# Linear attention and ternary-weight feed-forward, with residuals and layer norms

A Trainium2 kernel in Tile, and a series of changes to it. Each change is traced through the code, then its result is given.

Sixteen blocks of 512 rows (two per batch) pass through a main loop of 18 iterations: block i is projected, exponentiated and summed into a per-batch state, and block i - 2 is read out by `attend`. The generator `norm`, advanced by `more`, adds the attention result to `xs`, computes the layer-norm factors and queues one scalar activation per tile in `applies`. The generator `ffn_slots`, advanced by one early `next(slots)`, by `slot` and then by the tail loop, runs the feed-forward part's 128 slots: `enter`, `hidden`, `turn`, `product` and `outputs`. Tiles share slots by tag; tag `y` of pool `big` holds first the attention results and later the hidden rows of odd blocks. `tc.manual_schedule()` is entered before the loop, so each engine gets its work in code order, and tracked tile accesses supply the waits between engines.

## The reference

~~~python
import numpy as np
import jax
import jax.numpy as jnp
def _softmax(x, axis=-1):
    return jax.nn.softmax(x, axis=axis)
def _gelu(x):
    return jax.nn.gelu(x, approximate=True)
def _silu(x):
    return jax.nn.silu(x)
def _sigmoid(x):
    return jax.nn.sigmoid(x)
def _layernorm(x, axis=-1, eps=1e-05):
    m = jnp.mean(x, axis=axis, keepdims=True)
    v = jnp.var(x, axis=axis, keepdims=True)
    return (x - m) / jnp.sqrt(v + eps)
def _scatter_add(tgt, idx, src, axis=0):
    return tgt.at[idx].add(src)
def _segment_sum(src, seg, n):
    return jax.ops.segment_sum(src, seg, n)
kernel_name = 'mk_seq_postln_d1_jaxref_r4_7253f3'
def setup_inputs(seed: int=0):
    np.random.seed(seed)
    _w = jnp.asarray
    def _L0_attn_setup():
        import jax, jax.numpy as jnp
        import numpy as np
        B, N, C, H = (4, 2048, 256, 16)
        D = C // H
        EPS = 1e-05
        key = jax.random.key(seed)
        ks = jax.random.split(key, 10)
        s = 1.0 / np.sqrt(C)
        return {'x': jax.random.normal(ks[0], (B, N, C), jnp.float32), 'Wq': jax.random.uniform(ks[1], (C, C), jnp.float32, -s, s), 'bq': jax.random.uniform(ks[2], (C,), jnp.float32, -s, s), 'Wk': jax.random.uniform(ks[3], (C, C), jnp.float32, -s, s), 'bk': jax.random.uniform(ks[4], (C,), jnp.float32, -s, s), 'Wv': jax.random.uniform(ks[5], (C, C), jnp.float32, -s, s), 'bv': jax.random.uniform(ks[6], (C,), jnp.float32, -s, s), 'Wo': jax.random.uniform(ks[7], (C, C), jnp.float32, -s, s), 'bo': jax.random.uniform(ks[8], (C,), jnp.float32, -s, s), 'ln_g': jnp.ones((C,), jnp.float32), 'ln_b': jnp.zeros((C,), jnp.float32)}
    _L0_attn_in = _L0_attn_setup()
    def _L0_ffn_setup():
        import jax, jax.numpy as jnp
        import numpy as np
        LN_EPS = 1e-05
        def layer_norm(x, g, b):
            mu = jnp.mean(x, axis=-1, keepdims=True)
            var = jnp.mean(jnp.square(x - mu), axis=-1, keepdims=True)
            return (x - mu) * jax.lax.rsqrt(var + LN_EPS) * g + b
        def ternary_quant(w):
            scale = 1.0 / jnp.clip(jnp.mean(jnp.abs(w)), 1e-05)
            wq = jnp.clip(jnp.round(w * scale), -1.0, 1.0) / scale
            return w + jax.lax.stop_gradient(wq - w)
        key = jax.random.key(seed)
        ks = jax.random.split(key, 3)
        dim, hidden = (256, 1024)
        B, S = (8, 256)
        x = jax.random.normal(ks[0], (B, S, dim), dtype=jnp.float32)
        w1 = jax.random.normal(ks[1], (hidden, dim), dtype=jnp.float32) * 0.02
        w2 = jax.random.normal(ks[2], (dim, hidden), dtype=jnp.float32) * 0.02
        return {'x': x, 'ln1_g': jnp.ones((dim,), jnp.float32), 'ln1_b': jnp.zeros((dim,), jnp.float32), 'w1': w1, 'b1': jnp.zeros((hidden,), jnp.float32), 'ln2_g': jnp.ones((hidden,), jnp.float32), 'ln2_b': jnp.zeros((hidden,), jnp.float32), 'w2': w2, 'b2': jnp.zeros((dim,), jnp.float32)}
    _L0_ffn_in = _L0_ffn_setup()
    _d = {'L0_attn_x': _L0_attn_in['x'], 'L0_attn_Wq': _L0_attn_in['Wq'], 'L0_attn_bq': _L0_attn_in['bq'], 'L0_attn_Wk': _L0_attn_in['Wk'], 'L0_attn_bk': _L0_attn_in['bk'], 'L0_attn_Wv': _L0_attn_in['Wv'], 'L0_attn_bv': _L0_attn_in['bv'], 'L0_attn_Wo': _L0_attn_in['Wo'], 'L0_attn_bo': _L0_attn_in['bo'], 'L0_attn_ln_g': _L0_attn_in['ln_g'], 'L0_attn_ln_b': _L0_attn_in['ln_b'], 'L0_ffn_ln1_g': _L0_ffn_in['ln1_g'], 'L0_ffn_ln1_b': _L0_ffn_in['ln1_b'], 'L0_ffn_w1': _L0_ffn_in['w1'], 'L0_ffn_b1': _L0_ffn_in['b1'], 'L0_ffn_ln2_g': _L0_ffn_in['ln2_g'], 'L0_ffn_ln2_b': _L0_ffn_in['ln2_b'], 'L0_ffn_w2': _L0_ffn_in['w2'], 'L0_ffn_b2': _L0_ffn_in['b2']}
    _x0 = _d['L0_attn_x']
    _d['L0_attn_x'] = jax.random.normal(jax.random.fold_in(jax.random.key(seed), 1), (8, 1024, 256), dtype=_x0.dtype)
    del _x0
    return _d
def reference(L0_attn_x, L0_attn_Wq, L0_attn_bq, L0_attn_Wk, L0_attn_bk, L0_attn_Wv, L0_attn_bv, L0_attn_Wo, L0_attn_bo, L0_attn_ln_g, L0_attn_ln_b, L0_ffn_ln1_g, L0_ffn_ln1_b, L0_ffn_w1, L0_ffn_b1, L0_ffn_ln2_g, L0_ffn_ln2_b, L0_ffn_w2, L0_ffn_b2):
    def _L0_attn_ref(x, Wq, bq, Wk, bk, Wv, bv, Wo, bo, ln_g, ln_b):
        import jax, jax.numpy as jnp
        import numpy as np
        B, N, C, H = (4, 2048, 256, 16)
        D = C // H
        EPS = 1e-05
        b, n, c = x.shape
        q = x @ Wq.T + bq
        k = x @ Wk.T + bk
        v = x @ Wv.T + bv
        split = lambda z: z.reshape(b, n, H, D).transpose(0, 2, 1, 3)
        q, k, v = (split(q), split(k), split(v))
        q = jax.nn.softmax(q, axis=-1)
        k = jax.nn.softmax(k, axis=-2)
        state = jnp.einsum('bhnd,bhne->bhde', k, v)
        out = jnp.einsum('bhnd,bhde->bhne', q, state)
        out = out.transpose(0, 2, 1, 3).reshape(b, n, c)
        mu = out.mean(-1, keepdims=True)
        var = out.var(-1, keepdims=True)
        out = (out - mu) * jax.lax.rsqrt(var + EPS) * ln_g + ln_b
        return out @ Wo.T + bo
    def _L0_ffn_ref(x, ln1_g, ln1_b, w1, b1, ln2_g, ln2_b, w2, b2):
        import jax, jax.numpy as jnp
        import numpy as np
        LN_EPS = 1e-05
        def layer_norm(x, g, b):
            mu = jnp.mean(x, axis=-1, keepdims=True)
            var = jnp.mean(jnp.square(x - mu), axis=-1, keepdims=True)
            return (x - mu) * jax.lax.rsqrt(var + LN_EPS) * g + b
        def ternary_quant(w):
            scale = 1.0 / jnp.clip(jnp.mean(jnp.abs(w)), 1e-05)
            wq = jnp.clip(jnp.round(w * scale), -1.0, 1.0) / scale
            return w + jax.lax.stop_gradient(wq - w)
        h = layer_norm(x, ln1_g, ln1_b)
        h = jnp.einsum('bsd,hd->bsh', h, ternary_quant(w1)) + b1
        h = jax.nn.gelu(h, approximate=False)
        h = layer_norm(h, ln2_g, ln2_b)
        out = jnp.einsum('bsh,dh->bsd', h, ternary_quant(w2)) + b2
        return out
    x = L0_attn_x
    x = _layernorm(x + _L0_attn_ref(x, L0_attn_Wq, L0_attn_bq, L0_attn_Wk, L0_attn_bk, L0_attn_Wv, L0_attn_bv, L0_attn_Wo, L0_attn_bo, L0_attn_ln_g, L0_attn_ln_b), axis=-1)
    x = _layernorm(x + _L0_ffn_ref(x, L0_ffn_ln1_g, L0_ffn_ln1_b, L0_ffn_w1, L0_ffn_b1, L0_ffn_ln2_g, L0_ffn_ln2_b, L0_ffn_w2, L0_ffn_b2), axis=-1)
    return x
_drawn_inputs = setup_inputs
def setup_inputs(seed=0):
    import zlib
    import numpy as np
    out = dict(_drawn_inputs(seed))
    spreads = {'L0_attn_ln_g': (1.0, 0.2),
     'L0_attn_ln_b': (0.0, 0.1),
     'L0_ffn_ln1_g': (1.0, 0.2),
     'L0_ffn_ln1_b': (0.0, 0.1),
     'L0_ffn_b1': (0.0, 0.1),
     'L0_ffn_ln2_g': (1.0, 0.2),
     'L0_ffn_ln2_b': (0.0, 0.1),
     'L0_ffn_b2': (0.0, 0.1)}
    factors = {'L0_attn_bq': 8.0, 'L0_attn_bk': 8.0}
    for name, (base, spread) in spreads.items():
        noise = np.random.default_rng([zlib.crc32(name.encode()), seed]).standard_normal(out[name].shape)
        drawn = base * np.exp(spread * noise) if base else spread * noise
        out[name] = jnp.asarray(drawn.astype(out[name].dtype))
    for name, factor in factors.items():
        out[name] = (out[name] * factor).astype(out[name].dtype)
    return out
~~~

## The kernel

This version passes the check below.

~~~python
from contextlib import ExitStack
import concourse.bass as bass
import concourse.tile as tile
from concourse import mybir
from concourse.masks import make_identity
from concourse._compat import with_exitstack
F32 = mybir.dt.float32
I32 = mybir.dt.int32
F32R = mybir.dt.float32r
AF = mybir.ActivationFunctionType
ALU = mybir.AluOpType
AX = mybir.AxisListType
P = 128
EPS = 1e-5
ROUND = 12582912.0
RSQRT_SEED = float(0x5F3759DF)
@with_exitstack
def attn_ffn_postln_kernel(
    ctx: ExitStack,
    tc: tile.TileContext,
    x: bass.AP,
    wqkv: bass.AP,
    wo: bass.AP,
    w1: bass.AP,
    w2: bass.AP,
    rows: bass.AP,
    cols: bass.AP,
    out: bass.AP,
):
    nc = tc.nc
    B, N, C = x.shape
    HID = w1.shape[1]
    D = 16
    H = C // D
    KC = C // P
    HC = HID // P
    NT = N // P
    G = 4
    NB = NT // G
    TB = G * P
    const = ctx.enter_context(tc.tile_pool(name="const", bufs=1))
    xpool = ctx.enter_context(tc.tile_pool(name="xpool", bufs=1))
    small = ctx.enter_context(tc.tile_pool(name="small", bufs=4))
    big = ctx.enter_context(tc.tile_pool(name="big", bufs=1))
    ps = ctx.enter_context(tc.tile_pool(name="ps", bufs=2, space=bass.MemoryType.PSUM))
    wqkv_sb = const.tile([P, KC, 3 * C], F32, name="wqkv_sb")
    wo_sb = const.tile([P, KC, C], F32, name="wo_sb")
    t1 = const.tile([P, KC, HID], F32R, name="t1")
    t2 = const.tile([P, HC, C], F32R, name="t2")
    rows_sb = const.tile([P, 3, C], F32, name="rows_sb")
    cols_sb = const.tile([P, cols.shape[1]], F32, name="cols_sb")
    xs = [xpool.tile([P, NT, C], F32, tag=f"x{b}", name=f"x{b}") for b in range(B)]
    x0 = x[0].rearrange("(p t) c -> p t c", p=P)
    w3 = wqkv.rearrange("(k p) o -> p k o", p=P)
    bkv = const.tile([P, 2 * KC], F32, name="bkv")
    nc.sync.dma_start(xs[0][:, 0:G, :], x0[:, 0:G, :])
    nc.scalar.dma_start(wqkv_sb[:, :, C : 2 * C], w3[:, :, C : 2 * C])
    with nc.allow_non_contiguous_dma("two vectors of 256"):
        nc.gpsimd.dma_start(bkv, rows[C : 3 * C].rearrange("(i p) -> p i", p=P))
    nc.scalar.dma_start(wqkv_sb[:, :, 0:C], w3[:, :, 0:C])
    nc.gpsimd.dma_start(rows_sb[:, 0, :], rows[0:C].partition_broadcast(P))
    nc.sync.dma_start(xs[0][:, G:NT, :], x0[:, G:NT, :])
    nc.scalar.dma_start(cols_sb, cols)
    nc.scalar.dma_start(wo_sb, wo.rearrange("(k p) o -> p k o", p=P))
    nc.scalar.dma_start(wqkv_sb[:, :, 2 * C :], w3[:, :, 2 * C :])
    nc.gpsimd.dma_start(
        rows_sb[:, 1:3, :].rearrange("p a c -> p (a c)"),
        rows[3 * C : 5 * C].partition_broadcast(P),
    )
    for b in range(1, B):
        nc.sync.dma_start(xs[b], x[b].rearrange("(p t) c -> p t c", p=P))
    bq_b, bo_b, b2_b = rows_sb[:, 0, :], rows_sb[:, 1, :], rows_sb[:, 2, :]
    ln_g, ln_b = cols_sb[:, 0:2], cols_sb[:, 2:4]
    ln1_g, ln1_b = cols_sb[:, 4:6], cols_sb[:, 6:8]
    ln2_g, ln2_b = cols_sb[:, 8:16], cols_sb[:, 16:24]
    ident = const.tile([P, P], F32, name="ident")
    make_identity(nc, ident)
    ones = const.tile([P, P], F32, name="ones")
    nc.vector.memset(ones, 1.0)
    mask = const.tile([P, P], F32, name="mask")
    nc.gpsimd.memset(mask, 1.0)
    mask3 = mask.rearrange("p (h d) -> p h d", d=D)
    nc.gpsimd.affine_select(
        out=mask3, in_=mask3, compare_op=ALU.is_ge, fill=0.0, base=0,
        pattern=[[-D, P // D], [0, D]], channel_multiplier=1,
    )
    nc.gpsimd.affine_select(
        out=mask3, in_=mask3, compare_op=ALU.is_ge, fill=0.0, base=D - 1,
        pattern=[[D, P // D], [0, D]], channel_multiplier=-1,
    )
    def finish_all(steps):
        while True:
            try:
                next(steps)
            except StopIteration as end:
                return end.value
    def rsqrt(v, name):
        n = v.shape[1]
        y = small.tile([P, 2 * NT], F32, tag="ny", name=f"ny_{name}")[:, :n]
        t = small.tile([P, 2 * NT], F32, tag="nt", name=f"nt_{name}")[:, :n]
        yi = y.bitcast(I32)
        nc.vector.tensor_scalar(yi, v.bitcast(I32), 1, None, ALU.logical_shift_right)
        yield
        nc.vector.tensor_scalar(yi, yi, -1.0, RSQRT_SEED, ALU.mult, ALU.add)
        for step in range(3):
            yield
            nc.vector.tensor_tensor(t, y, y, ALU.mult)
            yield
            nc.vector.scalar_tensor_tensor(t, t, -0.5, v, ALU.mult, ALU.mult)
            yield
            nc.vector.scalar_tensor_tensor(y, t, 1.5, y, ALU.add, ALU.mult)
        return y
    gs1 = const.tile([P, KC], F32, name="gs1")
    inv2 = const.tile([P, 1], F32, name="inv2")
    brow = const.tile([P, HID], F32R, name="brow")
    ones_r = const.tile([P, P], F32R, name="ones_r")
    g2sum = const.tile([P, C], F32, name="g2sum")
    bout = const.tile([P, C], F32, name="bout")
    nc.vector.memset(ones_r.bitcast(F32), 1.0)
    def quantise(w, t_sb, inv, name):
        t_all = t_sb.rearrange("p a b -> p (a b)")
        n = t_all.shape[1]
        o = min(w.shape[1], 512)
        def pieces(what):
            for k in range(w.shape[0] // P):
                for c in range(0, w.shape[1], o):
                    piece = big.tile([P, TB], F32, tag="hA", bufs=4, name=f"{what}_{name}_{k}_{c}")
                    nc.sync.dma_start(piece[:, :o], w[k * P : (k + 1) * P, c : c + o])
                    yield k * w.shape[1] + c, piece[:, :o]
        def ahead(it):
            last = next(it)
            for piece in it:
                yield last
                last = piece
            yield last
        part = small.tile([P, 8], F32, tag="part", name=f"part_{name}")
        for i, piece in ahead(pieces("wm")):
            yield
            nc.vector.tensor_reduce(
                part[:, i // o : i // o + 1], piece, AX.X, ALU.add, apply_absolute_value=True
            )
        yield
        one = small.tile([P, 1], F32, tag="one", name=f"one_{name}")
        nc.vector.tensor_reduce(one, part[:, : n // o], AX.X, ALU.add)
        yield
        total = ps.tile([P, TB], F32, tag="tp", bufs=2, name=f"total_{name}")
        nc.tensor.matmul(total[:, 0:1], ones, one, start=True, stop=True)
        mean = small.tile([P, 1], F32, tag="mean", name=f"mean_{name}")
        nc.vector.tensor_scalar(mean, total[:, 0:1], 1.0 / (P * n), 1e-5, ALU.mult, ALU.max)
        scale = small.tile([P, 1], F32, tag="scale", name=f"scale_{name}")
        nc.vector.reciprocal(scale, mean)
        nc.vector.reciprocal(inv, scale)
        for i, piece in ahead(pieces("wq")):
            yield
            nc.vector.tensor_scalar(piece, piece, scale, 1.0, ALU.mult, ALU.min)
            nc.vector.tensor_scalar(piece, piece, -1.0, ROUND, ALU.max, ALU.add)
            nc.vector.tensor_scalar(t_all[:, i : i + o], piece, ROUND, None, ALU.subtract)
    def spread(made, cols, vec, name):
        if not made:
            made.append(big.tile([P, HC, P], F32, tag="h0", bufs=2, name=f"col_{name}"))
        for j in cols:
            nc.vector.tensor_scalar(made[0][:, j, :], ones, vec[:, j : j + 1], None, ALU.mult)
        return made[0]
    def prepare1():
        inv1 = const.tile([P, 1], F32, name="inv1")
        yield from quantise(w1, t1, inv1, "w1")
        nc.vector.tensor_scalar(gs1, ln1_g, inv1, None, ALU.mult)
        sel = const.tile([P, 1], F32, name="sel")
        nc.vector.tensor_tensor(sel, ident[:, 0:1], ident[:, 1:2], ALU.subtract)
        for j in range(0, HID, 512):
            yield
            b1_b = big.tile([P, TB], F32, tag="hA", bufs=4, name=f"b1_{j}")
            nc.sync.dma_start(
                b1_b, rows[5 * C + j : 5 * C + j + TB].partition_broadcast(P)
            )
            col = spread([], range(KC), ln1_b, f"1_{j}")
            yield
            pb = ps.tile([P, TB], F32, tag="tp", bufs=2, name=f"pb_{j}")
            for k in range(KC):
                nc.tensor.matmul(
                    pb, col[:, k, :], t1[:, k, j : j + 512].bitcast(F32),
                    start=(k == 0), stop=(k == KC - 1),
                )
            full = b1_b
            nc.vector.scalar_tensor_tensor(full, pb, inv1, b1_b, ALU.mult, ALU.add)
            yield
            hi = big.tile([P, TB], F32R, tag="hA", bufs=4, name=f"hi_{j}")
            nc.vector.tensor_copy(hi, full)
            nc.vector.tensor_scalar(full, full, ident[:, 1:2], None, ALU.mult)
            nc.vector.scalar_tensor_tensor(
                brow[:, j : j + 512], hi.bitcast(F32), sel, full, ALU.mult, ALU.add
            )
    def prepare2():
        yield from quantise(w2, t2, inv2, "w2")
        for i, vec in enumerate((ln2_g, ln2_b)):
            made = []
            for j in range(0, HC, 2):
                yield
                col = spread(made, (j, j + 1), vec, f"2_{i}")
            yield
            pg = ps.tile([P, TB], F32, tag="tp", bufs=2, name=f"ps2_{i}")
            for j in range(HC):
                nc.tensor.matmul(
                    pg[:, 0:C], col[:, j, :], t2[:, j, :].bitcast(F32),
                    start=(j == 0), stop=(j == HC - 1),
                )
            if i == 0:
                nc.vector.tensor_copy(g2sum, pg[:, 0:C])
            else:
                nc.vector.scalar_tensor_tensor(bout, pg[:, 0:C], inv2, b2_b, ALU.mult, ALU.add)
    rs2_all = const.tile([P, B * NT], F32, name="rs2_all")
    wo_c = const.tile([P, KC, C], F32, name="wo_c")
    crow = const.tile([P, C], F32, name="crow")
    def prepare0():
        yield
        col = spread([], range(KC), ln_b, "0")
        pc = ps.tile([P, TB], F32, tag="tp", bufs=2, name="ps_crow")
        for k in range(KC):
            nc.tensor.matmul(
                pc[:, 0:C], col[:, k, :], wo_sb[:, k, :], start=(k == 0), stop=(k == KC - 1)
            )
        nc.vector.tensor_tensor(crow, pc[:, 0:C], bo_b, ALU.add)
        yield
        pm = ps.tile([P, TB], F32, tag="tp", bufs=2, name="ps_mean")
        for k in range(KC):
            nc.vector.tensor_scalar(
                wo_c[:, k, :], wo_sb[:, k, :], ln_g[:, k : k + 1], None, ALU.mult
            )
            nc.tensor.matmul(
                pm[:, 0:C], ones, wo_c[:, k, :], start=(k == 0), stop=(k == KC - 1)
            )
        for k in range(KC):
            nc.vector.scalar_tensor_tensor(
                wo_c[:, k, :], pm[:, 0:C], -1.0 / C, wo_c[:, k, :], ALU.mult, ALU.add
            )
    order = ctx.enter_context(tc.manual_schedule())
    blocks = [(b, g) for b in range(B) for g in range(NB)]
    xT, q, qT, ekT, ek, pa = {}, {}, {}, {}, {}, {}
    mb, z, mx, a0, aT, sT, sm = {}, {}, {}, {}, {}, {}, {}
    ys, mvo = {}, {}
    def x_of(i):
        b, g = blocks[i]
        return xs[b][:, g * G : (g + 1) * G, :]
    def turned(dst, src, k, name):
        pt = ps.tile([P, TB], F32, tag="tp", bufs=2, name=name)
        for t in range(G):
            nc.tensor.transpose(pt[:, t * P : (t + 1) * P], src[:, t, k * P : (k + 1) * P], ident)
        nc.scalar.copy(dst, pt)
    def turn_x(i, k):
        if i >= len(blocks):
            return
        if k == 0:
            xT[i] = big.tile([P, KC, TB], F32, tag="xT", bufs=2, name=f"xT_{i}")
        turned(xT[i][:, k, :], x_of(i), k, f"ptx_{i}_{k}")
    def keys(i, c):
        b, g = blocks[i]
        if g == 0 and c == 0:
            mb[b] = small.tile([P, NB, KC], F32, tag="mb", name=f"mb_{b}")
            z[b] = small.tile([P, NB, KC], F32, tag="z", name=f"z_{b}")
        if c == 0:
            mx[i] = small.tile([P, KC], F32, tag="mx", name=f"mx_{i}")
            ekT[i] = []
        pk = ps.tile([P, TB], F32, tag="w", bufs=4, name=f"pk_{i}_{c}")
        for k in range(KC):
            nc.tensor.matmul(
                pk, wqkv_sb[:, k, C + c * P : C + (c + 1) * P], xT[i][:, k, :],
                start=(k == 0), stop=(k == KC - 1),
            )
        nc.vector.tensor_reduce(mx[i][:, c : c + 1], pk, AX.X, ALU.max)
        ekT[i].append(pk)
    def keys_exp(i):
        b, g = blocks[i]
        nb = small.tile([P, KC], F32, tag="nb", name=f"nb_{i}")
        nc.vector.tensor_tensor(mb[b][:, g, :], mx[i], bkv[:, 0:KC], ALU.add)
        more(1)
        nc.vector.tensor_tensor(nb, bkv[:, 0:KC], mb[b][:, g, :], ALU.subtract)
        dst = big.tile([P, KC, TB], F32, tag="ekT", name=f"ekT_{i}")
        for c in range(KC):
            nc.scalar.activation(
                dst[:, c, :], ekT[i][c], AF.Exp, bias=nb[:, c : c + 1],
                accum_out=z[b][:, g, c : c + 1],
            )
        ekT[i] = dst
    def turn_keys(i, t):
        if t == 0:
            ek[i] = big.tile([P, G, C], F32, tag="ek", name=f"ek_{i}")
        pt = ps.tile([P, TB], F32, tag="tp", bufs=2, name=f"pte_{i}_{t}")
        for n in range(2):
            for c in range(KC):
                nc.tensor.transpose(
                    pt[:, (n * KC + c) * P : (n * KC + c + 1) * P],
                    ekT[i][:, c, (t + n) * P : (t + n + 1) * P], ident,
                )
        nc.scalar.copy(ek[i][:, t : t + 2, :].rearrange("p t c -> p (t c)"), pt)
    def queries(i, t):
        if t == 0:
            q[i] = big.tile([P, G, C], F32, tag="q", bufs=2, name=f"q_{i}")
        pq = ps.tile([P, 2, C], F32, tag="w", bufs=4, name=f"pq_{i}_{t}")
        for n in range(2):
            for k in range(KC):
                nc.tensor.matmul(
                    pq[:, n, :], xT[i][:, k, (t + n) * P : (t + n + 1) * P],
                    wqkv_sb[:, k, 0:C], start=(k == 0), stop=(k == KC - 1),
                )
        nc.vector.tensor_tensor(
            q[i][:, t : t + 2, :], pq, bq_b.unsqueeze(1).to_broadcast([P, 2, C]), ALU.add
        )
    def heads(i):
        return q[i].rearrange("p t (h d) -> p (t h) d", d=D)
    def queries_max(i):
        qm = small.tile([P, G * H], F32, tag="qm", bufs=2, name=f"qm_{i}")
        nc.vector.tensor_reduce(qm, heads(i), AX.X, ALU.max)
        nc.gpsimd.tensor_tensor(
            heads(i), heads(i), qm.unsqueeze(2).to_broadcast([P, G * H, D]), ALU.subtract
        )
    def queries_exp(i):
        nc.scalar.activation(heads(i), heads(i), AF.Exp)
    def queries_sum(i):
        rq = small.tile([P, G * H], F32, tag="rq", bufs=2, name=f"rq_{i}")
        nc.vector.tensor_reduce(rq, heads(i), AX.X, ALU.add)
        more(1)
        nc.vector.reciprocal(rq, rq)
        nc.gpsimd.tensor_tensor(
            heads(i), heads(i), rq.unsqueeze(2).to_broadcast([P, G * H, D]), ALU.mult
        )
    def turn_queries(i, k):
        if not 0 <= i < len(blocks):
            return
        if k == 0:
            qT[i] = big.tile([P, KC, TB], F32, tag="qT", bufs=3, name=f"qT_{i}")
        turned(qT[i][:, k, :], q[i], k, f"ptq_{i}_{k}")
    def keys_x(i, c):
        if c == 0:
            pa[i] = ps.tile([P, KC, C], F32, tag="w", bufs=4, name=f"pa_{i}")
        for t in range(G):
            nc.tensor.matmul(
                pa[i][:, c, :], ek[i][:, t, c * P : (c + 1) * P], x_of(i)[:, t, :],
                start=(t == 0), stop=(t == G - 1),
            )
    def blocks_sum(b):
        m = small.tile([P, KC], F32, tag="m", name=f"m_{b}")
        nc.vector.tensor_tensor(m, mb[b][:, 0, :], mb[b][:, 1, :], ALU.max)
        e = small.tile([P, NB, KC], F32, tag="e", name=f"e_{b}")
        more(1)
        nc.vector.tensor_tensor(
            e, mb[b], m.unsqueeze(1).to_broadcast([P, NB, KC]), ALU.subtract
        )
        nc.scalar.activation(e, e, AF.Exp)
        return e, m
    def blocks_weights(b, e, m):
        nc.vector.tensor_tensor(z[b], z[b], e, ALU.mult)
        more(1)
        nc.vector.tensor_tensor(m, z[b][:, 0, :], z[b][:, 1, :], ALU.add)
        more(1)
        nc.vector.reciprocal(m, m)
        more(1)
        nc.vector.tensor_tensor(e, e, m.unsqueeze(1).to_broadcast([P, NB, KC]), ALU.mult)
    def first_block(b, e):
        for c in range(KC):
            nc.scalar.activation(
                a0[b][:, c, :], a0[b][:, c, :], AF.Copy, scale=e[:, 0, c : c + 1]
            )
    def second_block(b, e):
        for c in range(KC):
            nc.vector.scalar_tensor_tensor(
                a0[b][:, c, :], pa[2 * b + 1][:, c, :], e[:, 1, c : c + 1], a0[b][:, c, :],
                ALU.mult, ALU.add,
            )
    def state_turn(b):
        pt = ps.tile([P, TB], F32, tag="tp", bufs=2, name=f"pta_{b}")
        for k in range(KC):
            for c in range(KC):
                nc.tensor.transpose(
                    pt[:, (k * KC + c) * P : (k * KC + c + 1) * P],
                    a0[b][:, c, k * P : (k + 1) * P], ident,
                )
        aT[b] = big.tile([P, KC, C], F32, tag="aT", name=f"aT_{b}")
        nc.scalar.copy(aT[b].rearrange("p k c -> p (k c)"), pt)
    def state_values(b):
        pst = ps.tile([P, TB], F32, tag="tp", bufs=2, name=f"pst_{b}")
        sT[b] = big.tile([P, KC, P], F32, tag="sT", name=f"sT_{b}")
        for c in range(KC):
            for k in range(KC):
                nc.tensor.matmul(
                    pst[:, c * P : (c + 1) * P],
                    wqkv_sb[:, k, 2 * C + c * P : 2 * C + (c + 1) * P],
                    aT[b][:, k, c * P : (c + 1) * P], start=(k == 0), stop=(k == KC - 1),
                )
        for c in range(KC):
            nc.vector.scalar_tensor_tensor(
                sT[b][:, c, :], pst[:, c * P : (c + 1) * P], bkv[:, KC + c : KC + c + 1],
                mask, ALU.add, ALU.mult,
            )
    def state_out(b, c):
        if c == 0:
            sm[b] = big.tile([P, KC, P + C], F32, tag="sm", name=f"sm_{b}")
        pm = ps.tile([P, TB], F32, tag="tp", bufs=2, name=f"psm_{b}_{c}")
        s0, m0 = (0, P) if c == 0 else (C, 0)
        nc.tensor.transpose(pm[:, s0 : s0 + P], sT[b][:, c, :], ident)
        nc.tensor.matmul(
            pm[:, m0 : m0 + C], sT[b][:, c, :], wo_c[:, c, :], start=True, stop=True
        )
        nc.scalar.copy(sm[b][:, c, :], pm[:, 0 : P + C])
    def attend(i, t):
        if not 0 <= i < len(blocks):
            return
        b, g = blocks[i]
        if g == 0 and t == 0:
            mvo[b] = small.tile([P, NT, 2], F32, tag="mvo", name=f"mvo_{b}")
        if t == 0:
            ys[i] = big.tile([P, G, C], F32, tag="y", bufs=5, name=f"y_{i}")
        po = ps.tile([P, TB], F32, tag="o", bufs=2, name=f"po_{i}_{t}")
        for c in range(KC):
            nc.tensor.matmul(
                po[:, c * P : c * P + P + C], qT[i][:, c, t * P : (t + 1) * P],
                sm[b][:, c, :], start=(c == 0), stop=(c == KC - 1), skip_group_check=True,
            )
        o = big.tile([P, KC, P], F32, tag="o", bufs=4, name=f"o_{i}_{t}")
        nc.scalar.copy(o, po.rearrange("p (i c) -> p i c", c=P)[:, 0:4:3, :])
        nc.scalar.copy(ys[i][:, t, :], po[:, P : P + C])
        st = small.tile([P, 6], F32, tag="sto", name=f"sto_{i}_{t}")
        def rest():
            nc.vector.bn_stats(st, o.rearrange("p i c -> p (i c)"))
            yield
            nc.vector.bn_aggr(mvo[b][:, g * G + t, :], st)
        soon.append(rest())
    def norm(b, tiles):
        xb, n = xs[b], len(tiles)
        lo, hi = tiles[0], tiles[-1] + 1
        v = small.tile([P, 2 * NT], F32, tag="nv", name=f"nvo_{b}_{lo}")[:, :n]
        nc.vector.tensor_scalar(v, mvo[b][:, lo:hi, 1], EPS, None, ALU.add)
        yield
        rs = yield from rsqrt(v, f"o_{b}_{lo}")
        yield
        mv = small.tile([P, NT, 2], F32, tag="mvy", name=f"mvy_{b}_{lo}")[:, :n, :]
        late = []
        for t in tiles:
            nc.vector.scalar_tensor_tensor(
                xb[:, t, :], ys[2 * b + t // G][:, t % G, :], rs[:, t - lo : t - lo + 1],
                xb[:, t, :], ALU.mult, ALU.add,
            )
            yield
            st = small.tile([P, 6], F32, tag="st", name=f"st_y_{b}_{t}")
            nc.vector.bn_stats(st, xb[:, t, :])
            yield
            nc.vector.bn_aggr(mv[:, t - lo, :], st)
            yield
        v = small.tile([P, 2 * NT], F32, tag="nv", name=f"nvy_{b}_{lo}")[:, : 2 * n]
        nc.vector.tensor_scalar(v[:, :n], mv[:, :, 1], EPS, None, ALU.add)
        yield
        nc.vector.tensor_scalar(v[:, n:], mv[:, :, 1], 1.0 + EPS, EPS * EPS, ALU.mult, ALU.add)
        yield
        rs = yield from rsqrt(v, f"y_{b}_{lo}")
        yield
        sh = small.tile([P, NT], F32, tag="shy", name=f"shy_{b}_{lo}")[:, :n]
        nc.vector.scalar_tensor_tensor(sh, mv[:, :, 0], -1.0, rs[:, :n], ALU.mult, ALU.mult)
        rs2 = rs2_all[:, b * NT + lo : b * NT + hi]
        yield
        nc.vector.tensor_tensor(rs2, rs[:, n:], rs[:, :n], ALU.mult)
        yield
        nc.vector.tensor_tensor(rs2, rs2, v[:, :n], ALU.mult)
        for t in tiles:
            applies.append(
                (xb[:, t, :], sh[:, t - lo : t - lo + 1], rs[:, t - lo : t - lo + 1])
            )
    SLOTS = len(blocks) * HC
    LEAD = HC + 3
    h0, hT, h, u, pf, mv, rs, sc, ms = {}, {}, {}, {}, {}, {}, {}, {}, {}
    def halves(hi, lo, src, gain):
        nc.scalar.activation(hi, src, AF.Copy, scale=gain)
        nc.vector.scalar_tensor_tensor(lo, src, gain, hi.bitcast(F32), ALU.mult, ALU.subtract)
    def enter(i):
        b, g = blocks[i]
        h0[i] = big.tile([P, G, C], F32, tag="h0", bufs=2, name=f"h0_{i}")
        rs2 = rs2_all[:, b * NT + g * G : b * NT + (g + 1) * G]
        nc.gpsimd.tensor_tensor(
            h0[i], x_of(i), rs2.unsqueeze(2).to_broadcast([P, G, C]), ALU.mult
        )
        nc.gpsimd.tensor_tensor(
            x_of(i), x_of(i), bout.unsqueeze(1).to_broadcast([P, G, C]), ALU.add
        )
    def turn_input(i, k):
        if k == 0:
            tag, bufs = ("xT", 2) if i % 2 == 0 else ("qT", 3)
            hT[i] = [
                big.tile([P, KC, TB], F32R, tag=tag, bufs=bufs, name=f"hT_{i}_{s}")
                for s in range(2)
            ]
        pt = ps.tile([P, TB], F32, tag="tp", bufs=2, name=f"pth_{i}_{k}")
        for t in range(G):
            nc.tensor.transpose(
                pt[:, t * P : (t + 1) * P], h0[i][:, t, k * P : (k + 1) * P], ident
            )
        halves(hT[i][0][:, k, :], hT[i][1][:, k, :], pt, gs1[:, k : k + 1])
    def hidden(m):
        i, t, half = m // HC, m % HC // 2, m % 2
        if half == 0:
            if t == 0:
                h[i] = []
                mv[i] = small.tile([P, 2 * G, 2], F32, tag="mvh", name=f"mvh_{i}")
                if i == 0:
                    nc.vector.memset(mv[i][:, :G, :], 1.0)
            tag, bufs = ("hA", 4) if i % 2 == 0 else ("y", 5)
            h[i].append(big.tile([P, HID], F32, tag=tag, bufs=bufs, name=f"h_{i}_{t}"))
            h[i, t] = small.tile([P, 2], F32, tag="total", name=f"total_{i}_{t}")
        cols_j = slice(half * 512, (half + 1) * 512)
        ph = ps.tile([P, TB], F32, tag="w", bufs=4, name=f"ph_{m}")
        for s in range(2):
            for k in range(KC):
                nc.tensor.matmul(
                    ph, hT[i][s][:, k, t * P : (t + 1) * P], t1[:, k, cols_j],
                    start=(s == 0 and k == 0), stop=False,
                )
        nc.tensor.matmul(ph, ones_r, brow[:, cols_j], start=False, stop=True)
        nc.scalar.activation(
            h[i][t][:, cols_j], ph, AF.Gelu, accum_out=h[i, t][:, half : half + 1]
        )
        if half == 1:
            nc.vector.tensor_scalar(
                mv[i][:, G + t, 0:1], h[i, t][:, 0:1], h[i, t][:, 1:2], -1.0 / HID,
                ALU.add, ALU.mult,
            )
    def squares(i, t):
        sq = big.tile([P, HID], F32, tag="sq", name=f"sq_{i}_{t}")
        nc.scalar.activation(
            sq, h[i][t], AF.Square, bias=mv[i][:, G + t, 0:1], accum_out=mv[i][:, G + t, 1:2]
        )
    def turn(s):
        i, j = s // HC, s % HC
        tag, bufs = (("q", 2), ("ekT", 1), ("q", 2), ("ek", 1))[s % 4]
        u[s] = big.tile([P, 2, TB], F32R, tag=tag, bufs=bufs, name=f"u_{s}")
        pt = ps.tile([P, TB], F32, tag="tp", bufs=2, name=f"pt2_{s}")
        for t in range(G):
            nc.tensor.transpose(
                pt[:, t * P : (t + 1) * P], h[i][t][:, j * P : (j + 1) * P], ident
            )
        halves(u[s][:, 0, :], u[s][:, 1, :], pt, ln2_g[:, j : j + 1])
    def product(s):
        i, j = s // HC, s % HC
        if j == 0:
            pf[i] = [
                ps.tile([P, 2, C], F32, tag="o", bufs=2, name=f"pf_{i}_{n}") for n in range(2)
            ]
        for t in range(G):
            for n in range(2):
                nc.tensor.matmul(
                    pf[i][t // 2][:, t % 2, :], u[s][:, n, t * P : (t + 1) * P], t2[:, j, :],
                    start=(j == 0 and t % 2 == 0 and n == 0),
                    stop=(j == HC - 1 and n == 1), skip_group_check=True,
                )
    def finish(i, mean, rs):
        b, g = blocks[i]
        sh = small.tile([P, G], F32, tag="sh", name=f"sh_{i}")
        nc.vector.scalar_tensor_tensor(sh, mean, -1.0, rs, ALU.mult, ALU.mult)
        for t in range(G):
            x_t = x_of(i)[:, t, :]
            nc.gpsimd.tensor_scalar(
                x_t, x_t, rs[:, t : t + 1], sh[:, t : t + 1], ALU.mult, ALU.add
            )
        nc.sync.dma_start(
            out[b].rearrange("(p t) c -> p t c", p=P)[:, g * G : (g + 1) * G, :], x_of(i)
        )
    def add_mean(i, t):
        x_t = x_of(i)[:, t, :]
        nc.vector.scalar_tensor_tensor(x_t, g2sum, ms[i][:, t : t + 1], x_t, ALU.mult, ALU.add)
    def result_stats(i, t):
        if i == len(blocks) - 1 and t == 0:
            mv[i + 1] = small.tile([P, 2 * G, 2], F32, tag="mvh", name=f"mvh_{i + 1}")
        st = small.tile([P, 6], F32, tag="st", name=f"st_f3_{i}_{t}")
        nc.vector.bn_stats(st, x_of(i)[:, t, :])
        nc.vector.bn_aggr(mv[i + 1][:, t, :], st)
    def norms(s):
        i, j = s // HC, s % HC
        if j in (0, 1) and i > 0:
            result_stats(i - 1, 2 * j)
            result_stats(i - 1, 2 * j + 1)
        if i == len(blocks):
            return
        if j == 2:
            v = small.tile([P, 2 * G], F32, tag="nv", name=f"nv_f_{i}")
            nc.vector.tensor_scalar(v[:, :G], mv[i][:, :G, 1], EPS, None, ALU.add)
            nc.vector.tensor_scalar(v[:, G:], mv[i][:, G:, 1], 1.0 / HID, EPS, ALU.mult, ALU.add)
            rs[i] = finish_all(rsqrt(v, f"f_{i}"))
        if j == 3:
            if i > 0:
                finish(i - 1, mv[i][:, :G, 0], rs[i][:, :G])
            sc[i] = small.tile([P, G], F32, tag="sc", name=f"sc_{i}")
            nc.vector.tensor_scalar(sc[i], rs[i][:, G:], inv2, None, ALU.mult)
            ms[i] = small.tile([P, G], F32, tag="ms", name=f"ms_{i}")
            nc.vector.tensor_tensor(ms[i], sc[i], mv[i][:, G:, 0], ALU.mult)
        if j in (4, 5):
            add_mean(i, 2 * j - 8)
            add_mean(i, 2 * j - 7)
    def outputs(i):
        for t in range(G):
            x_t = x_of(i)[:, t, :]
            nc.vector.scalar_tensor_tensor(
                x_t, pf[i][t // 2][:, t % 2, :], sc[i][:, t : t + 1], x_t, ALU.mult, ALU.add
            )
    def ffn_slots():
        enter(0)
        yield
        turn_input(0, 0)
        turn_input(0, 1)
        for s in range(-LEAD, SLOTS):
            yield
            m = s + LEAD
            if m < SLOTS:
                if m % HC == 0 and m // HC + 1 < len(blocks):
                    enter(m // HC + 1)
                hidden(m)
                if m % HC in (5, 6) and m // HC + 1 < len(blocks):
                    turn_input(m // HC + 1, m % HC - 5)
            if 0 <= s + 2 < SLOTS:
                turn(s + 2)
            if m % 2 == 0 and 2 <= m < SLOTS + 2:
                squares((m - 2) // HC, (m - 2) % HC // 2)
            if s >= 0:
                norms(s)
                product(s)
                if s % HC == HC - 1:
                    outputs(s // HC)
        norms(SLOTS)
        norms(SLOTS + 1)
        last = len(blocks) - 1
        v = small.tile([P, 2 * NT], F32, tag="nv", name="nv_last")[:, :G]
        nc.vector.tensor_scalar(v, mv[last + 1][:, :G, 1], EPS, None, ALU.add)
        finish(last, mv[last + 1][:, :G, 0], finish_all(rsqrt(v, "last")))
    def preparations():
        yield from prepare0()
        yield from prepare1()
        yield from prepare2()
    prep, soon, later, applies, slots = preparations(), [], [], [], ffn_slots()
    def more(n):
        for _ in range(n):
            for queue in (soon, later):
                while queue and next(queue[0], soon) is soon:
                    queue.pop(0)
                if queue:
                    break
    def apply(n):
        for _ in range(n):
            if applies:
                x_t, sh, rs = applies.pop(0)
                nc.scalar.activation(x_t, x_t, AF.Identity, bias=sh, scale=rs)
    def slot():
        if ffn:
            next(slots, None)
    turn_x(0, 0)
    turn_x(0, 1)
    for i in range(len(blocks) + NB):
        real, ffn = i < len(blocks), i >= len(blocks)
        b, g = i // NB, i % NB
        first = g == 0 and b > 0
        if first:
            second_block(b - 1, e)
        if real:
            keys(i, 0)
        turn_x(i + 1, 0)
        apply(1)
        if first:
            state_turn(b - 1)
        slot()
        if real:
            keys(i, 1)
            keys_exp(i)
        if first:
            state_values(b - 1)
        slot()
        more(4)
        if real:
            queries(i, 0)
        next(prep, None)
        more(4)
        turn_x(i + 1, 1)
        if g == 1 and real:
            e, m = blocks_sum(b)
        if first:
            state_out(b - 1, 0)
            slot()
            state_out(b - 1, 1)
        else:
            attend(i - NB, 0)
        more(4)
        slot()
        if real:
            queries(i, 2)
            more(1)
            queries_max(i)
        if first:
            attend(i - NB, 0)
        more(4)
        if real:
            turn_keys(i, 0)
        if g == 1 and real:
            blocks_weights(b, e, m)
        attend(i - NB, 1)
        next(prep, None)
        more(6)
        slot()
        if real:
            turn_keys(i, 2)
        turn_queries(i - 1, 0)
        attend(i - NB, 2)
        apply(1)
        more(6)
        slot()
        if real:
            queries_exp(i)
            keys_x(i, 0)
        next(prep, None)
        more(6)
        turn_queries(i - 1, 1)
        apply(1)
        if real:
            queries_sum(i)
        attend(i - NB, 3)
        more(6)
        slot()
        if real:
            keys_x(i, 1)
            if g == 0:
                a0[b] = big.tile([P, KC, C], F32, tag="a0", bufs=2, name=f"a0_{b}")
                nc.scalar.copy(a0[b], pa[i])
            nc.gpsimd.tensor_tensor(
                x_of(i), x_of(i), crow.unsqueeze(1).to_broadcast([P, G, C]), ALU.add
            )
            if g == 1:
                first_block(b, e)
        apply(2)
        if i > 0:
            next(prep, None)
        if b == B:
            later.append(norm(B - 1, range(g * G, (g + 1) * G)))
        elif g == 1 and b > 0:
            later.append(norm(b - 1, range(NT)))
        if i == len(blocks) - 2:
            for _ in prep:
                pass
            next(slots)
    for _ in slots:
        more(8)
        apply(2)
    while soon or later or applies:
        more(1)
        apply(1)
_OUT_SHAPE = (8, 1024, 256)
def kernel(**inputs):
    import numpy as _np
    import concourse.bacc as _bacc
    import concourse.tile as _tile
    from concourse import mybir as _mybir
    from concourse.bass_utils import run_bass_kernel_spmd as _run
    a = {name: _np.asarray(v) for name, v in inputs.items()}
    at = {name[len("L0_attn_"):]: v for name, v in a.items() if name.startswith("L0_attn_")}
    ff = {name[len("L0_ffn_"):]: v for name, v in a.items() if name.startswith("L0_ffn_")}
    laid = {
        "x": at["x"],
        "wqkv": _np.concatenate([at["Wq"].T, at["Wk"].T, at["Wv"].T], axis=1),
        "wo": at["Wo"].T,
        "w1": ff["w1"].T,
        "w2": ff["w2"].T,
        "rows": _np.concatenate([at["bq"], at["bk"], at["bv"], at["bo"], ff["b2"], ff["b1"]]),
        "cols": _np.concatenate(
            [at["ln_g"], at["ln_b"], ff["ln1_g"], ff["ln1_b"], ff["ln2_g"], ff["ln2_b"]]
        ).reshape(-1, 128).T,
    }
    nc = _bacc.Bacc("TRN2", target_bir_lowering=False, num_devices=1)
    arrays, args = {}, []
    for name, v in laid.items():
        v = _np.ascontiguousarray(v)
        arrays[f"in_{name}_dram"] = v
        args.append(nc.dram_tensor(f"in_{name}_dram", v.shape, _mybir.dt.from_np(v.dtype), kind="ExternalInput").ap())
    args.append(nc.dram_tensor("out_0_dram", _OUT_SHAPE, _mybir.dt.float32, kind="ExternalOutput").ap())
    with _tile.TileContext(nc) as tc:
        attn_ffn_postln_kernel(tc, *args)
    r = _run(nc, [arrays], core_ids=[0])
    return r.results[0]["out_0_dram"]
~~~

## The check

Each version is built for the chip and then run in the instruction-level simulator with its race detector on. The run must end, and the outputs must be finite and agree with the reference within bounds. A version can fail by a data race (a PSUM bank conflict among them), a semaphore race, a deadlock, NaN or inf, wrong values, a read of memory that it has not written, or a refusal by the build. The simulator fills memory that was never written with NaN and refuses most reads of bytes that still belong to an earlier tile. Tile gives a tile its slot at its first write; tiles of one tag take their slots in the order in which the code first writes them, while other ready work may be reordered; a deadlock over slots is found when the kernel is built.

## Change 1, to the kernel above

~~~diff
--- before.py
+++ after.py
@@ -476,8 +476,8 @@
         nc.gpsimd.tensor_tensor(
             h0[i], x_of(i), rs2.unsqueeze(2).to_broadcast([P, G, C]), ALU.mult
         )
-        nc.gpsimd.tensor_tensor(
-            x_of(i), x_of(i), bout.unsqueeze(1).to_broadcast([P, G, C]), ALU.add
+        nc.gpsimd.dma_start(
+            x_of(i), bout.unsqueeze(1).to_broadcast([P, G, C]), accum_op=ALU.add
         )
     def turn_input(i, k):
         if k == 0:
@@ -715,7 +715,7 @@
         if real:
             queries_sum(i)
         attend(i - NB, 3)
-        more(6)
+        more(4)
         slot()
         if real:
             keys_x(i, 1)
@@ -725,25 +725,19 @@
             nc.gpsimd.tensor_tensor(
                 x_of(i), x_of(i), crow.unsqueeze(1).to_broadcast([P, G, C]), ALU.add
             )
-            if g == 1:
-                first_block(b, e)
-        apply(2)
+        more(4)
         if i > 0:
             next(prep, None)
         if b == B:
             later.append(norm(B - 1, range(g * G, (g + 1) * G)))
         elif g == 1 and b > 0:
             later.append(norm(b - 1, range(NT)))
-        if i == len(blocks) - 2:
+        if i == len(blocks) - 1:
             for _ in prep:
                 pass
-            next(slots)
     for _ in slots:
-        more(8)
-        apply(2)
-    while soon or later or applies:
-        more(1)
-        apply(1)
+        more(4)
+    more(1000)
 _OUT_SHAPE = (8, 1024, 256)
 def kernel(**inputs):
     import numpy as _np
~~~

The change adds bout to x_of(i) by an accumulating DMA, removes the call of first_block, the apply calls at and after each iteration's end, and the early next(slots), and resets the counts of more. Two things are to be checked: whether a0[b] is scaled by e[:, 0, :] before second_block adds to it, and whether every entry of applies is issued before enter reads its part of xs.

At g == 0, `nc.scalar.copy(a0[b], pa[i])` stores block 0's raw weighted sums. `blocks_weights` leaves in e the value exp(mb - m) / Z, with Z summed over both blocks' 1024 rows. At the next iteration `second_block(b - 1, e)` multiplies only `pa[2 * b + 1]` by `e[:, 1, c : c + 1]` and adds `a0[b]` as it stands. The factor `e[:, 0, c : c + 1]` sits in `first_block`, whose one call is deleted. Block 0 therefore enters `state_turn` too large by 1/e, a different factor for each key channel, while `state_values` adds the value bias at its true size. A row-wise norm cannot undo that.

`norm` makes 8 entries per batch, 64 in all. The first `norm` is queued at the end of i = 3, and three `apply(1)` calls remain per iteration, so iterations 4 to 17 pop at most 42. At least 22 entries, from batches 5 to 7, stay in the list, and `enter` reads unnormalised rows there. The a0 fault is met first: `second_block(0, e)` runs at i = 2 and the error reaches all eight batches.

Verdict: it gives wrong values.

Result: the version gave wrong values.

~~~text
output 0 (8, 1024, 256): relative error 5.946e-01 (under 2e-2 is asked for); farthest at (2, 19, 201): -1.896077036857605 for 0.5765141248703003
~~~

## Change 2, to the kernel above

~~~diff
--- before.py
+++ after.py
@@ -722,8 +722,8 @@
             if g == 0:
                 a0[b] = big.tile([P, KC, C], F32, tag="a0", bufs=2, name=f"a0_{b}")
                 nc.scalar.copy(a0[b], pa[i])
-            nc.gpsimd.tensor_tensor(
-                x_of(i), x_of(i), crow.unsqueeze(1).to_broadcast([P, G, C]), ALU.add
+            nc.gpsimd.dma_start(
+                x_of(i), crow.unsqueeze(1).to_broadcast([P, G, C]), accum_op=ALU.add
             )
             if g == 1:
                 first_block(b, e)
~~~

The change replaces the gpsimd addition of crow to x_of(i) with an accumulating DMA from the broadcast crow into the same bytes. Two things are to be checked: whether the DMA is ordered after the keys_x matmuls that read x_of(i) and before the reads in norm, and whether crow is completely written before the DMA and its broadcast pattern matches the destination element for element.

`keys_x(i, 0)` and `keys_x(i, 1)` read `x_of(i)` as the moving operand, and both are issued before the DMA. The DMA is tracked as an access to those bytes, so it waits for the matmuls. A batch's two DMAs are issued in iterations 2b and 2b + 1 on tiles 0–3 and 4–7, which are disjoint. `norm(b, ...)` is queued at the end of iteration 2b + 3, or of 16 and 17 for batch 7, and its vector read of `xb[:, t, :]` waits for the DMA's semaphore. The Trainium skill's DMA page states that the full count of 16 means all data have landed.

In iteration 0 `next(prep, None)` runs three times before the DMA. The second call reaches `nc.vector.tensor_tensor(crow, pc[:, 0:C], bo_b, ALU.add)`, which fills all 128 × 256 values, and the DMA waits on that write. The source repeats [P, 1, C] four times as F32; the F32 destination [P, 4, C] names each element once. The same page allows a repeated source and puts accumulation on the GpSimd queue, which is used here.

Verdict: it passes the check.

Result: the version passed the check.

## Change 3, to the kernel above

~~~diff
--- before.py
+++ after.py
@@ -347,7 +347,7 @@
         )
         nc.scalar.activation(e, e, AF.Exp)
         return e, m
-    def blocks_weights(b, e, m):
+    def blocks_scale(b, e, m):
         nc.vector.tensor_tensor(z[b], z[b], e, ALU.mult)
         more(1)
         nc.vector.tensor_tensor(m, z[b][:, 0, :], z[b][:, 1, :], ALU.add)
@@ -355,12 +355,11 @@
         nc.vector.reciprocal(m, m)
         more(1)
         nc.vector.tensor_tensor(e, e, m.unsqueeze(1).to_broadcast([P, NB, KC]), ALU.mult)
-    def first_block(b, e):
         for c in range(KC):
             nc.scalar.activation(
                 a0[b][:, c, :], a0[b][:, c, :], AF.Copy, scale=e[:, 0, c : c + 1]
             )
-    def second_block(b, e):
+    def blocks_add(b, e):
         for c in range(KC):
             nc.vector.scalar_tensor_tensor(
                 a0[b][:, c, :], pa[2 * b + 1][:, c, :], e[:, 1, c : c + 1], a0[b][:, c, :],
@@ -408,7 +407,7 @@
         if g == 0 and t == 0:
             mvo[b] = small.tile([P, NT, 2], F32, tag="mvo", name=f"mvo_{b}")
         if t == 0:
-            ys[i] = big.tile([P, G, C], F32, tag="y", bufs=5, name=f"y_{i}")
+            ys[i] = big.tile([P, G, C], F32, tag="y", bufs=4, name=f"y_{i}")
         po = ps.tile([P, TB], F32, tag="o", bufs=2, name=f"po_{i}_{t}")
         for c in range(KC):
             nc.tensor.matmul(
@@ -460,8 +459,10 @@
         yield
         nc.vector.tensor_tensor(rs2, rs2, v[:, :n], ALU.mult)
         for t in tiles:
-            applies.append(
-                (xb[:, t, :], sh[:, t - lo : t - lo + 1], rs[:, t - lo : t - lo + 1])
+            yield
+            nc.scalar.activation(
+                xb[:, t, :], xb[:, t, :], AF.Identity,
+                bias=sh[:, t - lo : t - lo + 1], scale=rs[:, t - lo : t - lo + 1],
             )
     SLOTS = len(blocks) * HC
     LEAD = HC + 3
@@ -500,8 +501,8 @@
                 mv[i] = small.tile([P, 2 * G, 2], F32, tag="mvh", name=f"mvh_{i}")
                 if i == 0:
                     nc.vector.memset(mv[i][:, :G, :], 1.0)
-            tag, bufs = ("hA", 4) if i % 2 == 0 else ("y", 5)
-            h[i].append(big.tile([P, HID], F32, tag=tag, bufs=bufs, name=f"h_{i}_{t}"))
+            tag = "hA" if i % 2 == 0 else "y"
+            h[i].append(big.tile([P, HID], F32, tag=tag, bufs=4, name=f"h_{i}_{t}"))
             h[i, t] = small.tile([P, 2], F32, tag="total", name=f"total_{i}_{t}")
         cols_j = slice(half * 512, (half + 1) * 512)
         ph = ps.tile([P, TB], F32, tag="w", bufs=4, name=f"ph_{m}")
@@ -599,7 +600,6 @@
             )
     def ffn_slots():
         enter(0)
-        yield
         turn_input(0, 0)
         turn_input(0, 1)
         for s in range(-LEAD, SLOTS):
@@ -630,7 +630,7 @@
         yield from prepare0()
         yield from prepare1()
         yield from prepare2()
-    prep, soon, later, applies, slots = preparations(), [], [], [], ffn_slots()
+    prep, soon, later, slots = preparations(), [], [], ffn_slots()
     def more(n):
         for _ in range(n):
             for queue in (soon, later):
@@ -638,11 +638,6 @@
                     queue.pop(0)
                 if queue:
                     break
-    def apply(n):
-        for _ in range(n):
-            if applies:
-                x_t, sh, rs = applies.pop(0)
-                nc.scalar.activation(x_t, x_t, AF.Identity, bias=sh, scale=rs)
     def slot():
         if ffn:
             next(slots, None)
@@ -653,25 +648,25 @@
         b, g = i // NB, i % NB
         first = g == 0 and b > 0
         if first:
-            second_block(b - 1, e)
+            blocks_add(b - 1, e)
         if real:
             keys(i, 0)
+        more(2)
         turn_x(i + 1, 0)
-        apply(1)
         if first:
             state_turn(b - 1)
         slot()
         if real:
             keys(i, 1)
             keys_exp(i)
+        more(2)
         if first:
             state_values(b - 1)
         slot()
-        more(4)
         if real:
             queries(i, 0)
         next(prep, None)
-        more(4)
+        more(2)
         turn_x(i + 1, 1)
         if g == 1 and real:
             e, m = blocks_sum(b)
@@ -681,7 +676,7 @@
             state_out(b - 1, 1)
         else:
             attend(i - NB, 0)
-        more(4)
+        more(3)
         slot()
         if real:
             queries(i, 2)
@@ -689,33 +684,31 @@
             queries_max(i)
         if first:
             attend(i - NB, 0)
-        more(4)
+        more(3)
         if real:
             turn_keys(i, 0)
         if g == 1 and real:
-            blocks_weights(b, e, m)
+            blocks_scale(b, e, m)
         attend(i - NB, 1)
         next(prep, None)
-        more(6)
+        more(3)
         slot()
         if real:
             turn_keys(i, 2)
         turn_queries(i - 1, 0)
         attend(i - NB, 2)
-        apply(1)
-        more(6)
+        more(3)
         slot()
         if real:
             queries_exp(i)
             keys_x(i, 0)
         next(prep, None)
-        more(6)
+        more(3)
         turn_queries(i - 1, 1)
-        apply(1)
         if real:
             queries_sum(i)
         attend(i - NB, 3)
-        more(6)
+        more(3)
         slot()
         if real:
             keys_x(i, 1)
@@ -725,25 +718,19 @@
             nc.gpsimd.tensor_tensor(
                 x_of(i), x_of(i), crow.unsqueeze(1).to_broadcast([P, G, C]), ALU.add
             )
-            if g == 1:
-                first_block(b, e)
-        apply(2)
+        more(3)
         if i > 0:
             next(prep, None)
         if b == B:
             later.append(norm(B - 1, range(g * G, (g + 1) * G)))
         elif g == 1 and b > 0:
             later.append(norm(b - 1, range(NT)))
-        if i == len(blocks) - 2:
+        if i == len(blocks) - 1:
             for _ in prep:
                 pass
-            next(slots)
     for _ in slots:
-        more(8)
-        apply(2)
-    while soon or later or applies:
-        more(1)
-        apply(1)
+        more(4)
+    more(1000)
 _OUT_SHAPE = (8, 1024, 256)
 def kernel(**inputs):
     import numpy as _np
~~~

The change moves first_block's scaling into blocks_scale, issues the activations of applies inside norm, gives tag y four slots, lowers the counts of more, and starts ffn_slots later. Two things are to be checked: whether norm's reads of each ys tile are issued before a later y tile needs that slot, and whether norm has written rs2_all and xs for a block before enter reads them.

An 8-tile `norm` takes 60 advances and reads tile t of `ys` at advance 13 + 3t, so block 12 is finished with at advance 22 of norm(6). Each `rest` costs one advance, so iterations 4 to 15 give `later` 6 × 56 = 336. Five norms use 295, leaving norm(5) at 41. Iteration 16 gives 23, of which norm(5) takes 18; iteration 17 gives 8 before its third `slot()`. norm(6) then stands at 13, and the y tiles of blocks 12–15 hold all four slots.

That tenth slot call runs `hidden(8)`, whose Gelu writes `h[1][0]` and waits for a `y` slot. The Trainium skill's PSUM page calls the ScalarE and VectorE queues strict FIFO. Behind the Gelu stand the scalar copies of `attend(15, 1)`; its `bn_stats` waits for them on VectorE; norm(6)'s advances 19 and 22 stand behind that. The `po` tiles of t = 1 and 2 keep both PSUM `o` slots, so t = 3 stops too.

`enter(1)` and `enter(2)` read batches 0 and 1, normed by iteration 8. The `y` circle cannot open.

Verdict: it deadlocks.

Result: the version deadlocked.

~~~text
DeadlockException: Deadlock detected!
Tile h_1_0_3175 (needed by I-3183, InstActivation from kernel.py::516) is waiting for a slot of tag 'y' of pool 'big' (bufs=4); all of that tag's slots are held by y_12_2672, y_13_2809, y_14_3022, y_15_3158.
Tile po_15_3_3253 (needed by I-3254, InstMatmult from kernel.py::413) is waiting for a slot of tag 'o' of pool 'ps' (bufs=2); all of that tag's slots are held by po_15_1_3190, po_15_2_3218.
If the tiles on a line above must be live at the same time, raise bufs= for their tag or give some of them another tag.
  line 762, in kernel: with _tile.TileContext(nc) as tc:
~~~

## Change 4, to the kernel above

~~~diff
--- before.py
+++ after.py
@@ -347,7 +347,7 @@
         )
         nc.scalar.activation(e, e, AF.Exp)
         return e, m
-    def blocks_weights(b, e, m):
+    def blocks_scale(b, e, m):
         nc.vector.tensor_tensor(z[b], z[b], e, ALU.mult)
         more(1)
         nc.vector.tensor_tensor(m, z[b][:, 0, :], z[b][:, 1, :], ALU.add)
@@ -355,12 +355,11 @@
         nc.vector.reciprocal(m, m)
         more(1)
         nc.vector.tensor_tensor(e, e, m.unsqueeze(1).to_broadcast([P, NB, KC]), ALU.mult)
-    def first_block(b, e):
         for c in range(KC):
             nc.scalar.activation(
                 a0[b][:, c, :], a0[b][:, c, :], AF.Copy, scale=e[:, 0, c : c + 1]
             )
-    def second_block(b, e):
+    def blocks_add(b, e):
         for c in range(KC):
             nc.vector.scalar_tensor_tensor(
                 a0[b][:, c, :], pa[2 * b + 1][:, c, :], e[:, 1, c : c + 1], a0[b][:, c, :],
@@ -408,7 +407,7 @@
         if g == 0 and t == 0:
             mvo[b] = small.tile([P, NT, 2], F32, tag="mvo", name=f"mvo_{b}")
         if t == 0:
-            ys[i] = big.tile([P, G, C], F32, tag="y", bufs=5, name=f"y_{i}")
+            ys[i] = big.tile([P, G, C], F32, tag="y", bufs=4, name=f"y_{i}")
         po = ps.tile([P, TB], F32, tag="o", bufs=2, name=f"po_{i}_{t}")
         for c in range(KC):
             nc.tensor.matmul(
@@ -460,8 +459,10 @@
         yield
         nc.vector.tensor_tensor(rs2, rs2, v[:, :n], ALU.mult)
         for t in tiles:
-            applies.append(
-                (xb[:, t, :], sh[:, t - lo : t - lo + 1], rs[:, t - lo : t - lo + 1])
+            yield
+            nc.scalar.activation(
+                xb[:, t, :], xb[:, t, :], AF.Identity,
+                bias=sh[:, t - lo : t - lo + 1], scale=rs[:, t - lo : t - lo + 1],
             )
     SLOTS = len(blocks) * HC
     LEAD = HC + 3
@@ -500,8 +501,8 @@
                 mv[i] = small.tile([P, 2 * G, 2], F32, tag="mvh", name=f"mvh_{i}")
                 if i == 0:
                     nc.vector.memset(mv[i][:, :G, :], 1.0)
-            tag, bufs = ("hA", 4) if i % 2 == 0 else ("y", 5)
-            h[i].append(big.tile([P, HID], F32, tag=tag, bufs=bufs, name=f"h_{i}_{t}"))
+            tag = "hA" if i % 2 == 0 else "y"
+            h[i].append(big.tile([P, HID], F32, tag=tag, bufs=4, name=f"h_{i}_{t}"))
             h[i, t] = small.tile([P, 2], F32, tag="total", name=f"total_{i}_{t}")
         cols_j = slice(half * 512, (half + 1) * 512)
         ph = ps.tile([P, TB], F32, tag="w", bufs=4, name=f"ph_{m}")
@@ -599,7 +600,6 @@
             )
     def ffn_slots():
         enter(0)
-        yield
         turn_input(0, 0)
         turn_input(0, 1)
         for s in range(-LEAD, SLOTS):
@@ -630,7 +630,7 @@
         yield from prepare0()
         yield from prepare1()
         yield from prepare2()
-    prep, soon, later, applies, slots = preparations(), [], [], [], ffn_slots()
+    prep, soon, later, slots = preparations(), [], [], ffn_slots()
     def more(n):
         for _ in range(n):
             for queue in (soon, later):
@@ -638,11 +638,6 @@
                     queue.pop(0)
                 if queue:
                     break
-    def apply(n):
-        for _ in range(n):
-            if applies:
-                x_t, sh, rs = applies.pop(0)
-                nc.scalar.activation(x_t, x_t, AF.Identity, bias=sh, scale=rs)
     def slot():
         if ffn:
             next(slots, None)
@@ -653,25 +648,25 @@
         b, g = i // NB, i % NB
         first = g == 0 and b > 0
         if first:
-            second_block(b - 1, e)
+            blocks_add(b - 1, e)
         if real:
             keys(i, 0)
+        more(3)
         turn_x(i + 1, 0)
-        apply(1)
         if first:
             state_turn(b - 1)
         slot()
         if real:
             keys(i, 1)
             keys_exp(i)
+        more(3)
         if first:
             state_values(b - 1)
         slot()
-        more(4)
         if real:
             queries(i, 0)
         next(prep, None)
-        more(4)
+        more(3)
         turn_x(i + 1, 1)
         if g == 1 and real:
             e, m = blocks_sum(b)
@@ -693,29 +688,27 @@
         if real:
             turn_keys(i, 0)
         if g == 1 and real:
-            blocks_weights(b, e, m)
+            blocks_scale(b, e, m)
         attend(i - NB, 1)
         next(prep, None)
-        more(6)
+        more(4)
         slot()
         if real:
             turn_keys(i, 2)
         turn_queries(i - 1, 0)
         attend(i - NB, 2)
-        apply(1)
-        more(6)
+        more(4)
         slot()
         if real:
             queries_exp(i)
             keys_x(i, 0)
         next(prep, None)
-        more(6)
+        more(4)
         turn_queries(i - 1, 1)
-        apply(1)
         if real:
             queries_sum(i)
         attend(i - NB, 3)
-        more(6)
+        more(4)
         slot()
         if real:
             keys_x(i, 1)
@@ -725,25 +718,19 @@
             nc.gpsimd.tensor_tensor(
                 x_of(i), x_of(i), crow.unsqueeze(1).to_broadcast([P, G, C]), ALU.add
             )
-            if g == 1:
-                first_block(b, e)
-        apply(2)
+        more(4)
         if i > 0:
             next(prep, None)
         if b == B:
             later.append(norm(B - 1, range(g * G, (g + 1) * G)))
         elif g == 1 and b > 0:
             later.append(norm(b - 1, range(NT)))
-        if i == len(blocks) - 2:
+        if i == len(blocks) - 1:
             for _ in prep:
                 pass
-            next(slots)
     for _ in slots:
-        more(8)
-        apply(2)
-    while soon or later or applies:
-        more(1)
-        apply(1)
+        more(4)
+    more(1000)
 _OUT_SHAPE = (8, 1024, 256)
 def kernel(**inputs):
     import numpy as _np
~~~

The change scales a0 in blocks_scale, moves the activations of applies into norm, sets tag y to four slots, sets most more calls to three or four steps, and starts ffn_slots later. Two things are to be checked: whether enter for each block follows norm's writes of its rs2_all and xs, and whether each y slot's last read in norm precedes the write that reuses it.

`enter(i)` for i > 0 is issued at m = 8(i - 1). An 8-tile `norm` takes 60 advances, and a batch's two real iterations give `later` 36 + 40, so norm(0) to norm(5) end by iteration 15. norm(6) ends in iteration 17, before `enter(12)` at m = 88. norm(7)'s two parts then need 80 more advances, 20 tail slots, before `enter(14)` at m = 104. This order holds.

Tile t of `ys` is read at advance 13 + 3t. Iterations 16 and 17 give 33 advances each: norm(6) passes 22 and 34, freeing the y slots of blocks 12 and 13 for `h[1][0]` and `h[1][1]`, and norm(7)'s first part stands at 7. Blocks 14 and 15 keep the other two slots.

The first tail slot is m = 12. Its Gelu writes `h[1][2]` and waits on ScalarE for block 14's slot, freed at advance 22. In the same slot `turn(3)` queues a scalar copy into `hi` behind that Gelu, and the vector op writing `lo` waits for `hi`. Advances 8 to 22 come from later `more(4)` calls, behind `lo` on VectorE's strict FIFO. Each waits for the other.

Verdict: it deadlocks.

Result: the version deadlocked.

~~~text
DeadlockException: Deadlock detected!
Tile h_1_2_3343 (needed by I-3351, InstActivation from kernel.py::516) is waiting for a slot of tag 'y' of pool 'big' (bufs=4); all of that tag's slots are held by h_1_0_3218, h_1_1_3274, y_14_3049, y_15_3201.
Tile pt2_4_3392 (needed by I-3393, InstMatmult from kernel.py::535) is waiting for a slot of tag 'tp' of pool 'ps' (bufs=2); all of that tag's slots are held by pt2_3_3353, pth_2_0_3384.
If the tiles on a line above must be live at the same time, raise bufs= for their tag or give some of them another tag.
  line 762, in kernel: with _tile.TileContext(nc) as tc:
~~~

## Change 5, to the kernel above

~~~diff
--- before.py
+++ after.py
@@ -476,8 +476,8 @@
         nc.gpsimd.tensor_tensor(
             h0[i], x_of(i), rs2.unsqueeze(2).to_broadcast([P, G, C]), ALU.mult
         )
-        nc.gpsimd.tensor_tensor(
-            x_of(i), x_of(i), bout.unsqueeze(1).to_broadcast([P, G, C]), ALU.add
+        nc.gpsimd.dma_start(
+            x_of(i), bout.unsqueeze(1).to_broadcast([P, G, C]), accum_op=ALU.add
         )
     def turn_input(i, k):
         if k == 0:
@@ -711,7 +711,6 @@
         next(prep, None)
         more(6)
         turn_queries(i - 1, 1)
-        apply(1)
         if real:
             queries_sum(i)
         attend(i - NB, 3)
@@ -725,25 +724,21 @@
             nc.gpsimd.tensor_tensor(
                 x_of(i), x_of(i), crow.unsqueeze(1).to_broadcast([P, G, C]), ALU.add
             )
-            if g == 1:
-                first_block(b, e)
-        apply(2)
+        more(6)
         if i > 0:
             next(prep, None)
         if b == B:
             later.append(norm(B - 1, range(g * G, (g + 1) * G)))
         elif g == 1 and b > 0:
             later.append(norm(b - 1, range(NT)))
-        if i == len(blocks) - 2:
+        if i == len(blocks) - 1:
             for _ in prep:
                 pass
-            next(slots)
     for _ in slots:
-        more(8)
-        apply(2)
-    while soon or later or applies:
+        for _ in range(4):
+            more(6)
+    while soon or later:
         more(1)
-        apply(1)
 _OUT_SHAPE = (8, 1024, 256)
 def kernel(**inputs):
     import numpy as _np
~~~

The change adds bout by an accumulating DMA in enter, drops the call of first_block and several apply calls, including those of the tail, raises the counts of more, and drops the early next(slots). Two things are to be checked: whether the remaining apply calls issue every entry of applies before enter reads that block, and whether a0[b] carries the factor e[:, 0, :] when second_block reads it.

`norm` appends one entry per tile, 64 over eight batches, and norm(0) is queued at the end of i = 3. Two `apply(1)` calls are left, after `turn_x(i + 1, 0)` and after `attend(i - NB, 2)`, so iterations 4 to 17 pop at most 28 entries, and the tail loops no longer call `apply`. `applies.pop(0)` takes the oldest, so at least the last 36 remain: tiles 4–7 of batch 3 and all of batches 4–7. From `enter(7)` on, `h0` is built from rows that have neither their mean removed nor their scale applied.

`nc.scalar.copy(a0[b], pa[i])` stores block 0's raw sums. `blocks_weights` leaves e = exp(mb - m) / Z, and `second_block` applies `e[:, 1, c : c + 1]` to the second block while adding `a0[b]` unchanged. `first_block`, which carries `e[:, 0, c : c + 1]`, has lost its call. Block 0's part is too large by 1/e, a different factor for each key channel, so the later row norm does not cancel it. This fault is met first, at i = 2, and spoils every batch, those with issued entries included.

Verdict: it gives wrong values.

Result: the version gave wrong values.

~~~text
output 0 (8, 1024, 256): relative error 5.957e-01 (under 2e-2 is asked for); farthest at (2, 19, 201): -1.896077036857605 for 0.5765141248703003
~~~
